# Graph network: time-encoded edge attention, node update, edge and node layers

A Trainium2 kernel in raw Bass, and a series of changes to it. Each change is traced through the code, then its result is given.

The kernel projects 6250 nodes into a transposed node table in groups of 512 columns, then passes over the edges in chunks of 1024 that cycle through seven buffer slots, each chunk serving a window of 80 destination nodes. In the attention pass TensorE transposes and multiplies into PSUM, VectorE builds phases, masks, running maxima and the accumulated sums in `acc`, and ScalarE computes sines and exponentials and keeps the maxima in `tops_so_far`. Further rounds move the windows when a chunk spans more nodes than one window holds. Later sections normalise the sums, update the nodes, and run the edge and node layers. Within a block the engines are ordered against each other by hand-written semaphores, most of them incremented by the producing instruction and many waited for with a count derived from the group or chunk number.

## The inputs

The reference program's inputs, by name, type and shape:

~~~text
x: float32 [6250, 128]
src: int32 [200000]
dst: int32 [200000]
edge_attr_32: float32 [200000, 32]
edge_weight: float32 [200000]
node_vec: float32 [6250]
L0_gnn_time_w: float32 [32]
L0_gnn_time_b: float32 [32]
L0_gnn_Wx: float32 [128, 128]
L0_gnn_bx: float32 [128]
L0_gnn_Wq: float32 [128, 128]
L0_gnn_bq: float32 [128]
L0_gnn_Wk: float32 [128, 128]
L0_gnn_bk: float32 [128]
L0_gnn_Wv: float32 [128, 128]
L0_gnn_bv: float32 [128]
L0_gnn_We: float32 [128, 64]
L0_gnn_W_ac: float32 [128, 128]
L0_gnn_b_ac: float32 [128]
L1_gnn_We1: float32 [256, 128]
L1_gnn_be1: float32 [128]
L1_gnn_We2: float32 [128, 128]
L1_gnn_be2: float32 [128]
L1_gnn_Wn1: float32 [256, 128]
L1_gnn_bn1: float32 [128]
L1_gnn_Wn2: float32 [128, 128]
L1_gnn_bn2: float32 [128]
~~~

## The kernel

This version passes the check below. Parts that the changes do not touch are left out, as marked.

~~~python
from contextlib import ExitStack
from math import pi
import concourse.bass as bass
from concourse import mybir
F32 = mybir.dt.float32
BF16 = mybir.dt.bfloat16
I32 = mybir.dt.int32
ALU = mybir.AluOpType
ACT = mybir.ActivationFunctionType
AX_X = mybir.AxisListType.X
P = 128
D = 128
FE = 32
J = 8
CH = P * J
HALF = CH // 2
W = 80
SLOTS = 7
G = 512
GB = G // P
ROW = 1 + D
A2 = 2 * FE + 1
NEVER = -1.0e30
LOW = -1.0e20
ROUND = 1.5 * 2.0**23
EPS = 1.0e-5
GAMMA = 0.1
def gnn_kernel(nc, x, src, dst, edge_attr, edge_weight, node_vec, time_w, time_b, Wx, bx, Wq, bq, Wk, bk,
               Wv, bv, We, W_ac, b_ac, We1, be1, We2, be2, Wn1, bn1, Wn2, bn2, out):
    N = x.shape[0]
    E = src.shape[0]
    NCH = -(-E // CH)
    LAST = E - CH
    DUP = NCH * CH - E
    SKIP = DUP // P
    TURNS = NCH // SLOTS
    NG = -(-(N + W) // G)
    NP = NG * G
    BLOCKS = NP // P
    FULL, REST = N // P, N % P
    ROUNDS = -(-N // W)
    SCALE = float(D) ** -0.5
    assert NCH % SLOTS == 0 and TURNS > 1 and REST and FULL // GB == NG - 1
    h_table = nc.dram_tensor("h_table", [NP, ROW], F32)
    qk_table = nc.dram_tensor("qk_table", [P, 2, NP], F32)
    hT_dram = nc.dram_tensor("hT_dram", [P, NP], F32)
    p_table = nc.dram_tensor("p_table", [NP, D], F32)
    r_table = nc.dram_tensor("r_table", [NP, D], F32)
    den_dram = nc.dram_tensor("den_dram", [2, NP], F32)
    start_dram = nc.dram_tensor("start_dram", [2, NCH], F32)
    with ExitStack() as whole:
        def sb(name, shape, dt=F32, ctx=whole):
            return ctx.enter_context(nc.sbuf_tensor(name, shape, dt))
        def sem(name, ctx=whole):
            return ctx.enter_context(nc.semaphore(name))
        def val(eng, v):
            return v if isinstance(v, int) else eng.snap(v)
        def again(eng, s, v):
            if not isinstance(v, int) or v > 0:
                eng.wait_ge(s, v)
        ident = sb("ident", [P, P])
        ones = sb("ones", [P, P])
        iota_row = sb("iota_row", [P, W])
        iota_b = sb("iota_b", [P, W], BF16)
        start_i = sb("start_i", [1, NCH], I32)
        start_b = sb("start_b", [P, NCH])
        span_i = sb("span_i", [1, 1], I32)
        wvT = sb("wvT", [P, D])
        we_bvT = sb("we_bvT", [A2, D])
        aT = sb("aT", [P, D])
        bac_c = sb("bac_c", [P, 1])
        tw_b = sb("tw_b", [P, FE])
        tb_b = sb("tb_b", [P, FE])
# ... lines 74 to 78 left out
        def early_sem(name):
            early_sems.append(sem(name, early))
            return early_sems[-1]
        def col(v):
            return v.rearrange("(p o) -> p o", o=1)
        def row(v):
            return v.rearrange("(o d) -> o d", o=1)
        def place(e, g, unit):
            return g * unit if isinstance(g, int) else e.snap(g * unit, min_val=0, max_val=(NG - 1) * unit)
        PEEL = 5
        assert (NG - PEEL) % 2 == 0 and NG > PEEL + 2
        def pipelined(e, *stages):
            most = max(lag for lag, _ in stages)
            assert most + 2 <= PEEL
            def apart(t):
                for lag, stage in stages:
                    if 0 <= t - lag < NG:
                        stage(t - lag, (t - lag) % 2)
            for t in range(PEEL):
                apart(t)
            with e.Fori(0, (NG - PEEL) // 2 - 1) as m:
                for t in (PEEL, PEEL + 1):
                    for lag, stage in stages:
                        stage(m * 2 + (t - lag), (t - lag) % 2)
            for t in range(NG - 2, NG + most):
                apart(t)
# ... lines 105 to 111 left out
        with ExitStack() as ctx:
# ... lines 113 to 128 left out
            CP = (NCH - 1) // 3
# ... lines 130 to 136 left out
            ps = [ctx.enter_context(nc.psum_tensor(f"psA{k}", [P, 512], F32)) for k in range(8)]
# ... lines 138 to 160 left out
            FIRST = 16 * 5
            LOADS = 16 * 11
# ... lines 163 to 203 left out
            def _(e):
# ... lines 205 to 232 left out
                for k, tile in enumerate((wq, wv, wac)):
                    e.transpose(p_w[:, k * P:(k + 1) * P], tile[:, :], ident[:, :])
                e.transpose(p_w2[0:2 * FE, 0:P], we_bk[:, 0:2 * FE], ident[:, :]).then_inc(w_turned, 1)
            @block.scalar
            def _(e):
                e.dma_start(dst_a[:, :, :], dst[0:3 * CP * CH].rearrange("(p k c) -> p k c", k=3, c=CH)).then_inc(dst_in, 16)
                e.dma_start(dst_z[:, :], row(dst[LAST:E])).then_inc(dst_in, 16)
                for tile, m in ((wq, Wq), (wk, Wk), (wv, Wv), (wac, W_ac)):
                    e.dma_start(tile[:, :], m).then_inc(loads, 16)
                e.dma_start(we_bk[:, 0:2 * FE], We).then_inc(loads, 16)
                with nc.allow_non_contiguous_dma(reason="bias columns, 128 numbers each"):
                    e.dma_start(we_bk[:, 2 * FE:A2], col(bk)).then_inc(loads, 16)
                    e.dma_start(bq_c[:, :], col(bq)).then_inc(loads, 16)
                    e.dma_start(bac_c[:, :], col(b_ac)).then_inc(loads, 16)
                e.dma_start(tw_raw[:, :], time_w.partition_broadcast(P)).then_inc(loads, 16)
                e.dma_start(tb_raw[:, :], time_b.partition_broadcast(P)).then_inc(loads, 16)
                e.dma_start(we_bvT[2 * FE:A2, :], row(bv)).then_inc(loads, 16)
                e.wait_ge(w_turned, 1)
                e.activation(wxT[:, :], p_w[:, 0:P], ACT.Copy).then_inc(w_copied, 1)
                e.activation(nv_cols[:, :], p_w[:, P:P + BLOCKS], ACT.Copy).then_inc(w_copied, 1)
                e.wait_ge(first_in, FIRST)
                def copy_x(g, k):
                    again(e, rows_full, val(e, g - 1))
                    e.wait_ge(xT_full, val(e, g + 1))
                    e.sem_inc(passed, 1)
                    e.activation(xT[k][:, :], p_xT[k][:, :], ACT.Copy).then_inc(xT_done, 1)
                def copy_h(g, k):
                    at = place(e, g, G)
                    e.wait_ge(hT_full, val(e, g + 1))
                    e.sem_inc(passed, 1)
                    e.activation(hT[:, bass.ds(at, G)], p_hT[k][:, :], ACT.Identity, bias=bx_c[:, 0:1]).then_inc(hT_done, 1)
                def store(g, k):
                    at, seen = val(e, g * G), val(e, g + 1)
                    e.wait_ge(rows_done, seen)
                    e.sem_inc(passed, 1)
                    e.dma_start(h_table[bass.ds(at, G), :].rearrange("(b p) d -> p b d", p=P), h_rows[k][:, :, :]).then_inc(h_out[k], 16)
                pipelined(e, (0, copy_x), (1, copy_h), (2, store))
                e.wait_ge(h_out[0], 16 * (NG - NG // 2))
                e.wait_ge(h_out[1], 16 * (NG // 2))
            @block.vector
            def _(e):
# ... lines 274 to 278 left out
                def copy_rows(g, k):
# ... lines 280 to 283 left out
                    e.tensor_tensor(h_rows[k][:, :, 1:ROW], p_rows[k][:, :].rearrange("p (b d) -> p b d", d=D),
                                    bx_b[:, :].unsqueeze(1).broadcast_to([P, GB, D]), ALU.add).then_inc(rows_done, 1)
                e.wait_ge(w_copied, 2)
                pipelined(e, (1, copy_rows))
                e.wait_ge(w_turned, 2)
                e.tensor_copy(wqT[:, :], p_w[:, 0:P])
                e.tensor_copy(wvT[:, :], p_w[:, P:2 * P])
                e.tensor_copy(we_bvT[0:2 * FE, :], p_w2[0:2 * FE, 0:P])
                e.tensor_tensor(dT[:, :], p_w[:, 2 * P:3 * P], wac[:, :], ALU.subtract).then_inc(w_copied, 1)
                e.wait_ge(w_copied, 3)
                e.scalar_tensor_tensor(out=aT[:, :], in0=ident[:, :], scalar=-GAMMA, in1=dT[:, :], op0=ALU.mult, op1=ALU.add)
                e.wait_ge(loads, LOADS)
                e.tensor_scalar(tw_b[:, :], tw_raw[:, :], 1.0 / (2.0 * pi), None, ALU.mult)
                e.tensor_scalar(tb_b[:, :], tb_raw[:, :], 1.0 / (2.0 * pi), 0.25, ALU.mult, ALU.add)
                e.tensor_copy(iota_b[:, :], iota_row[:, :])
                e.wait_ge(ends_in, 32)
                e.tensor_copy(start_i[:, :], ends_r[:, 0, :])
                e.tensor_tensor(span_r[:, :], ends_r[:, 1, :], ends_r[:, 0, :], ALU.subtract).then_inc(ends_done, 1)
                e.wait_ge(ends_done, 5)
                e.tensor_reduce(span_m[:, :], span_r[:, :], AX_X, ALU.max).then_inc(ends_done, 1)
                e.wait_ge(ends_done, 6)
                e.tensor_copy(span_i[:, :], span_m[:, :]).then_inc(ends_done, 1)
            steps.close()
        moved = sem("moved")
        back_in = sem("back_in")
        def move_windows():
            with ExitStack() as ctx:
                block = ctx.enter_context(nc.Block())
                @block.vector
                def _(e):
                    e.tensor_scalar(start_b[:, :], start_b[:, :], float(W), float(N), ALU.add, ALU.min).then_inc(moved, 1)
                    e.wait_ge(moved, 1)
                    e.tensor_copy(start_i[:, :], start_b[0:1, :]).then_inc(moved, 1)
                    e.wait_ge(moved, 2)
                    e.sem_clear(moved)
        def pick(e, index):
            return e.value_load(start_i[0:1, bass.ds(index, 1)], min_val=0, max_val=N)
        def shift(c, k):
            return c[0] + (c[1] + k) // SLOTS, (c[1] + k) % SLOTS
        def number(c):
            return c[0] * SLOTS + c[1]
        def is_last(c):
            return isinstance(c[0], int) and number(c) == NCH - 1
        def is_first(c):
            return isinstance(c[0], int) and number(c) == 0
        def gathered(c, r):
            skipped = 16 * SKIP if c[1] == SLOTS - 1 else 0
            return c[0] * (16 * J) + r * (TURNS * 16 * J - skipped) + (16 * J - (skipped if is_last(c) else 0))
        def chunks(e, run, apart_first=None):
            for u in range(SLOTS):
                (apart_first or run)((0, u))
# ... lines 335 to 339 left out
        with ExitStack() as ctx:
# ... lines 341 to 343 left out
            dst_c = [sb(f"dst_c{k}", [P, J], I32, ctx=ctx) for k in range(SLOTS)]
            when = [sb(f"when{k}", [P, J], ctx=ctx) for k in range(SLOTS)]
            feat = [sb(f"feat{k}", [P, J, FE], ctx=ctx) for k in range(SLOTS)]
            qk_win = [sb(f"qk_win{k}", [P, W], ctx=ctx) for k in range(SLOTS)]
            qk_two = [sb(f"qk_two{k}", [P, 2, W], ctx=ctx) for k in range(SLOTS)]
            top_d = [sb(f"top_d{k}", [W + 1, 2, W], ctx=ctx) for k in range(SLOTS)]
            gap = sb("gap", [P, J], ctx=ctx)
            dist = sb("dist", [P, J], ctx=ctx)
            turns_w = sb("turns_w", [P, J // 2, FE, 2], ctx=ctx)
            turns = sb("turns", [P, J // 2, FE, 2], ctx=ctx)
            turns_r = sb("turns_r", [P, J // 2, FE, 2], ctx=ctx)
            in_win = sb("in_win", [P, J], BF16, ctx=ctx)
            other = sb("other", [P, J, W], BF16, ctx=ctx)
            heT1 = sb("heT1", [P, CH], ctx=ctx)
            heT2 = sb("heT2", [P, HALF], ctx=ctx)
            score = sb("score", [P, J, W], ctx=ctx)
            top_j = sb("top_j", [P, W], ctx=ctx)
            top_n = sb("top_n", [W, 1], ctx=ctx)
            top = sb("top", [P, W], ctx=ctx)
            rise = sb("rise", [P, W], ctx=ctx)
            fade = sb("fade", [P, W], ctx=ctx)
            prob = sb("prob", [P, J, W], ctx=ctx)
            qT = [sb(f"qT{k}", [P, G], ctx=ctx) for k in range(2)]
            qk = [sb(f"qk{k}", [P, 2, G], ctx=ctx) for k in range(2)]
            p_turn = [ctx.enter_context(nc.psum_tensor(f"p_turn{k}", [P, 512], F32)) for k in range(4)]
            p_score = [ctx.enter_context(nc.psum_tensor(f"p_score{k}", [P, J // 2, W], F32)) for k in range(2)]
            p_sum = ctx.enter_context(nc.psum_tensor("p_sum", [P, 2, W], F32))
            p_small = ctx.enter_context(nc.psum_tensor("p_small", [P, P + 2 * W], F32))
            level = p_turn[3][:, 0:W]
            p_topT, p_tops = p_small[0:W, 0:P], p_small[:, P:P + 2 * W]
            p_top, p_qbk = p_small[:, P:P + W], p_small[:, P + W:P + 2 * W]
            loaded = [sem(f"loaded{k}") for k in range(SLOTS)]
            win_in = [early_sem(f"win_in{k}") for k in range(SLOTS)]
            rows_in = [sem(f"rows_in{k}") for k in range(SLOTS)]
            q_full = early_sem("q_full")
            q_done = early_sem("q_done")
            k1_full = early_sem("k1_full")
            k1_done = early_sem("k1_done")
# ... lines 382 to 405 left out
            below_done = sem("below_done")
            fade_done = sem("fade_done")
            prob_done = sem("prob_done")
            kept_top = sem("kept_top")
            faded = sem("faded")
            sum_full = sem("sum_full")
            added = sem("added")
            cut_done = sem("cut_done")
            ready = sem("ready")
            READY = 3 * SLOTS + 3
            with ExitStack() as c2:
                block = c2.enter_context(nc.Block())
                @block.gpsimd
                def _(e):
                    for k in range(SLOTS):
                        e.memset(rest[k][:, :, A2 - 1:A2, :], 1.0).then_inc(ready, 1)
                    for k in range(2):
                        e.memset(qk[k][:, 1, :], 0.0).then_inc(ready, 1)
                @block.vector
                def _(e):
                    e.memset(p_sum[:, :, :], 0.0).then_inc(ready, 1)
                    for k in range(SLOTS):
                        e.memset(qk_two[k][:, :, :], 0.0).then_inc(ready, 1)
                        e.memset(top_d[k][:, :, :], 0.0).then_inc(ready, 1)
            def layer0_round(r):
                at_first = isinstance(r, int)
                base = r * TURNS
                with ExitStack() as c2:
                    block = c2.enter_context(nc.Block())
                    def count(c):
                        return (c[0] + base) * SLOTS + c[1]
                    @block.sync
                    def _(e):
                        def store_qk(g, k):
                            at, seen = val(e, g * G), val(e, g + 1)
                            e.wait_ge(k1_done, seen)
                            e.wait_ge(k2_done, seen)
                            e.sem_inc(passed, 1)
                            e.dma_start(qk_table[:, :, bass.ds(at, G)], qk[k][:, :, :]).then_inc(qk_out[k], 16)
                        def load_window(c):
# ... lines 446 to 448 left out
                            for k in range(2):
                                e.dma_start(qk_two[u][k:P:2, k, :], qk_table[0:2 * FE, 1, bass.ds(start, W)]).then_inc(win_in[u], 16)
                            e.dma_start(top_d[u][W:W + 1, :, :], qk_table[2 * FE:A2, 1, bass.ds(start, W)].unsqueeze(1).broadcast_to([1, 2, W])).then_inc(win_in[u], 16)
                        def load_edges(c):
                            i, u = c
# ... lines 454 to 462 left out
                        def load(c):
                            load_edges(c)
                            load_window(c)
                        if at_first:
                            for u in range(SLOTS):
                                load_edges((0, u))
                            pipelined(e, (1, store_qk))
                            e.wait_ge(qk_out[0], 16 * (NG - NG // 2))
                            e.wait_ge(qk_out[1], 16 * (NG // 2))
                            e.wait_ge(ready, READY)
                            for u in range(SLOTS):
# ... lines 474 to 493 left out
                    def _(e):
# ... lines 495 to 523 left out
                        def turn_top(c):
                            n = count(c)
                            e.wait_ge(top_j_done, val(e, n + 1))
                            again(e, level_done, val(e, n))
                            e.transpose(p_topT, top_j[:, :], ident[:, :]).then_inc(topT_full, 1)
                        def spread_top(c):
                            e.wait_ge(top_d_done, val(e, count(c) + 1))
                            e.matmul(p_tops, ones[0:W + 1, :], top_d[c[1]][:, :, :], start=True, stop=True).then_inc(top_full, 1)
# ... lines 532 to 541 left out
                        def step(c):
                            if not is_last(c):
                                turn(shift(c, 1))
                            turn_top(c)
                            if not is_first(c):
                                sums(shift(c, -1))
                            spread_top(c)
                            if not is_last(c):
                                scores(shift(c, 1))
                        def make_q(g, k):
                            at = place(e, g, G)
                            again(e, q_done, val(e, g - 1))
                            e.matmul(p_turn[k][:, :], wqT[:, :], hT[:, bass.ds(at, G)], start=True, stop=True).then_inc(q_full, 1)
                        def make_qk(g, k):
                            before = val(e, g)
                            e.wait_ge(q_done, val(e, g + 1))
                            again(e, k1_done, before)
                            e.matmul(p_turn[2][:, :], wk[:, :], qT[k][:, :], start=True, stop=True).then_inc(k1_full, 1)
                            again(e, k2_done, before)
                            e.matmul(p_turn[3][0:A2, :], we_bk[:, :], qT[k][:, :], start=True, stop=True).then_inc(k2_full, 1)
                        e.wait_ge(ready, READY)
                        if at_first:
                            pipelined(e, (0, make_q), (1, make_qk))
                            e.wait_ge(k1_done, NG)
                            e.wait_ge(k2_done, NG)
                        turn((0, 0))
                        scores((0, 0))
# ... lines 569 to 571 left out
                    def _(e):
                        def times(c):
                            u = c[1]
                            e.wait_ge(phase_done, val(e, count(c) + 1))
                            e.sem_inc(passed, 1)
                            e.activation(rest[u][:, :, 0:FE, :], feat[u][:, :, :].rearrange("p (k q) f -> p k f q", q=2), ACT.Copy)
                            part = rest[u][:, :, FE:2 * FE, :]
                            e.activation(part, part, ACT.Sin, scale=-2.0 * pi).then_inc(he_done, 1)
                        def copy_turns(c):
                            n = count(c)
                            n0, n1 = val(e, n), val(e, n + 1)
                            for q in (2, 0, 1):
# ... lines 584 to 586 left out
                                to = heT2[:, :] if q == 2 else heT1[:, q * HALF:(q + 1) * HALF]
                                e.activation(to, p_turn[q][:, :], ACT.Copy).then_inc(turn_done[q], 1)
                        def exps(c):
                            n = count(c)
                            n0, n1 = val(e, n), val(e, n + 1)
                            start = pick(e, number(c))
                            e.wait_ge(below_done, n1)
                            e.sem_inc(passed, 1)
                            e.activation(prob[:, :, :], prob[:, :, :], ACT.Exp).then_inc(prob_done, 1)
                            again(e, faded, n0)
                            e.sem_inc(passed, 1)
                            e.activation(fade[:, :], rise[:, :], ACT.Exp).then_inc(fade_done, 1)
                            e.activation(tops_so_far[:, bass.ds(start, W)], top[:, :], ACT.Copy).then_inc(kept_top, 1)
                        def step(c):
                            if not is_last(c):
                                copy_turns(shift(c, 1))
                                if not is_last(shift(c, 1)):
                                    times(shift(c, 2))
                            exps(c)
                        def copy_q(g, k):
                            again(e, k2_full, val(e, g - 1))
                            e.wait_ge(q_full, val(e, g + 1))
                            e.sem_inc(passed, 1)
                            e.activation(qT[k][:, :], p_turn[k][:, :], ACT.Identity, bias=bq_c[:, 0:1]).then_inc(q_done, 1)
                        def copy_k2(g, k):
                            again(e, qk_out[k], val(e, (g - k) * 8))
                            e.wait_ge(k2_full, val(e, g + 1))
                            e.sem_inc(passed, 1)
                            e.activation(qk[k][0:A2, 1, :], p_turn[3][0:A2, :], ACT.Copy, scale=SCALE).then_inc(k2_done, 1)
                        e.wait_ge(ready, READY)
                        if at_first:
# ... lines 618 to 623 left out
                    def _(e):
                        def phases(c):
                            i, u = c
                            n1 = val(e, count(c) + 1)
                            e.wait_ge(rows_in[u], val(e, gathered(c, r)))
                            e.tensor_tensor(gap[:, :], he[u][:, :, 0:1].rearrange("p j o -> p (j o)"), when[u][:, :], ALU.subtract).then_inc(gap_done, 1)
                            e.wait_ge(gap_done, n1)
                            e.scalar_tensor_tensor(out=dist[:, :], in0=gap[:, :], scalar=-1.0, in1=gap[:, :], op0=ALU.mult,
                                                   op1=ALU.max).then_inc(dist_done, 1)
                            e.wait_ge(dist_done, n1)
                            e.tensor_tensor(turns_w[:, :, :, :], dist[:, :].rearrange("p (k q) -> p k q", q=2).unsqueeze(2).broadcast_to([P, J // 2, FE, 2]),
                                            tw_b[:, :].unsqueeze(1).unsqueeze(3).broadcast_to([P, J // 2, FE, 2]), ALU.mult).then_inc(turns_w_done, 1)
                            e.wait_ge(turns_w_done, n1)
                            e.tensor_tensor(turns[:, :, :, :], turns_w[:, :, :, :], tb_b[:, :].unsqueeze(1).unsqueeze(3).broadcast_to([P, J // 2, FE, 2]),
                                            ALU.add).then_inc(turns_done, 1)
                            e.wait_ge(turns_done, n1)
                            e.tensor_scalar(turns_r[:, :, :, :], turns[:, :, :, :], ROUND, None, ALU.add).then_inc(turns_r_done, 1)
                            e.wait_ge(turns_r_done, n1)
                            e.scalar_tensor_tensor(out=rest[u][:, :, FE:2 * FE, :], in0=turns_r[:, :, :, :], scalar=-ROUND,
                                                   in1=turns[:, :, :, :], op0=ALU.add, op1=ALU.subtract).then_inc(phase_done, 1)
                        def places(c):
                            i, u = c
                            n = count(c)
                            n0, n1 = val(e, n), val(e, n + 1)
                            e.wait_ge(loaded[u], val(e, (i + base) * 64 + 64))
                            if is_last(c):
                                e.memset(dst_c[u][:, 0:DUP // P], -1).then_inc(cut_done, 1)
                                e.memset(dst_c[u][0:DUP % P, DUP // P:DUP // P + 1], -1).then_inc(cut_done, 1)
                                e.wait_ge(cut_done, val(e, r * 2 + 2))
                            again(e, other_done, n0)
                            e.tensor_scalar(in_win[:, :], dst_c[u][:, :], start_b[:, bass.ds(number(c), 1)], None, ALU.subtract).then_inc(in_win_done, 1)
                        def others(c):
                            n = count(c)
                            n0, n1 = val(e, n), val(e, n + 1)
                            e.wait_ge(in_win_done, n1)
                            for h in range(2):
                                again(e, masked[h], n0)
                            e.tensor_tensor(other[:, :, :], in_win[:, :].unsqueeze(2).broadcast_to([P, J, W]),
                                            iota_b[:, :].unsqueeze(1).broadcast_to([P, J, W]), ALU.not_equal).then_inc(other_done, 1)
                        def masks(c):
                            n = count(c)
                            n1 = val(e, n + 1)
                            e.wait_ge(other_done, n1)
                            again(e, below_done, val(e, n))
                            for h in range(2):
                                e.wait_ge(score_full[h], n1)
                                e.scalar_tensor_tensor(out=score[:, 4 * h:4 * h + 4, :], in0=other[:, 4 * h:4 * h + 4, :], scalar=NEVER,
                                                       in1=p_score[h][:, :, :], op0=ALU.mult, op1=ALU.add).then_inc(masked[h], 1)
                            for h in range(2):
                                e.wait_ge(masked[h], n1)
                            e.tensor_reduce(top_j[:, :], score[:, :, :].rearrange("p j w -> p w j"), AX_X, ALU.max).then_inc(top_j_done, 1)
                        def tops_of_nodes(c):
                            e.wait_ge(topT_full, val(e, count(c) + 1))
                            e.tensor_reduce(top_n[:, :], p_topT, AX_X, ALU.max).then_inc(top_n_done, 1)
                        def diagonals(c):
                            e.wait_ge(top_n_done, val(e, count(c) + 1))
                            e.tensor_scalar(top_d[c[1]][0:W, 0, :], ident[0:W, 0:W], top_n[:, 0:1], None, ALU.mult).then_inc(top_d_done, 1)
                        starts = {}
                        def pick_start(c):
# ... lines 683 to 687 left out
                        def belows(c):
                            n = count(c)
                            n0, n1 = val(e, n), val(e, n + 1)
                            start = starts["now"]
                            again(e, kept_top, n0)
                            e.wait_ge(top_full, n1)
                            before = tops_so_far[:, bass.ds(start, W)]
                            e.tensor_tensor(top[:, :], before, p_top, ALU.max).then_inc(top_done, 1)
                            e.wait_ge(top_done, n1)
                            e.tensor_tensor(level, top[:, :], p_qbk, ALU.subtract).then_inc(level_done, 1)
                            e.tensor_tensor(rise[:, :], before, top[:, :], ALU.subtract).then_inc(rise_done, 1)
                            again(e, sum_full, n0)
                            e.wait_ge(level_done, n1)
                            e.tensor_tensor(prob[:, :, :], score[:, :, :], level.unsqueeze(1).broadcast_to([P, J, W]),
                                            ALU.subtract).then_inc(below_done, 1)
                        def add(c, start):
                            n = count(c)
                            n0, n1 = val(e, n), val(e, n + 1)
                            here = acc[:, :, bass.ds(start, W)]
                            again(e, added, n0)
                            e.wait_ge(fade_done, n1)
                            e.tensor_tensor(here, here, fade[:, :].unsqueeze(1).broadcast_to([P, 2, W]), ALU.mult).then_inc(faded, 1)
                            e.wait_ge(faded, n1)
                            e.wait_ge(sum_full, n1)
                            e.tensor_tensor(here, here, p_sum[:, :, :], ALU.add).then_inc(added, 1)
                        def step(c):
                            if not is_last(c):
                                places(shift(c, 1))
                            tops_of_nodes(c)
                            if not is_last(c):
                                others(shift(c, 1))
                            pick_start(c)
                            diagonals(c)
                            if not is_last(c) and not is_last(shift(c, 1)):
                                phases(shift(c, 2))
                            if not is_first(c):
                                add(shift(c, -1), starts["before"])
                            belows(c)
                            if not is_last(c):
                                masks(shift(c, 1))
                        def copy_k1(g, k):
                            again(e, qk_out[k], val(e, (g - k) * 8))
                            e.wait_ge(k1_full, val(e, g + 1))
                            e.tensor_scalar(qk[k][:, 0, :], p_turn[2][:, :], SCALE, None, ALU.mult).then_inc(k1_done, 1)
                        e.wait_ge(ready, READY)
                        if at_first:
                            pipelined(e, (1, copy_k1))
                            e.wait_ge(k2_done, NG)
                        phases((0, 0))
                        phases((0, 1))
                        places((0, 0))
                        others((0, 0))
                        masks((0, 0))
                        chunks(e, step)
                        add((TURNS - 1, SLOTS - 1), starts["now"])
            layer0_round(0)
            spread_out = nc.values_load(span_i[0:1, 0:1], min_val=0, max_val=N)
            with nc.If(spread_out >= W):
# ... lines 746 to 751 left out
                    def _(e):
                        e.dma_start(start_b[:, :], start_dram[0, :].partition_broadcast(P)).then_inc(back_in, 16)
                    @block.vector
                    def _(e):
                        e.wait_ge(back_in, 16)
                        e.tensor_copy(start_i[:, :], start_b[0:1, :])
# ... lines 758 to 760 left out
            def _(e):
                for used in early_sems:
                    e.sem_clear(used)
# ... lines 764 to 772 left out
        be2n = sb("be2n", [1, D])
        with ExitStack() as ctx:
            X = sb("X", [P, BLOCKS, D], ctx=ctx)
            we1 = sb("we1", [P, 2, D], ctx=ctx)
            we2 = sb("we2", [P, D], ctx=ctx)
            we2T = sb("we2T", [P, D], ctx=ctx)
            be2_c = sb("be2_c", [P, 1], ctx=ctx)
            be1_b = sb("be1_b", [P, D], ctx=ctx)
            nought = sb("nought", [P, G], ctx=ctx)
            den = sb("den", [BLOCKS, P], ctx=ctx)
            den_e = sb("den_e", [BLOCKS, P], ctx=ctx)
            rden = sb("rden", [BLOCKS, P], ctx=ctx)
            rden_b = [sb(f"rden_b{k}", [P, G], ctx=ctx) for k in range(2)]
            mean_v = sb("mean_v", [P, G], ctx=ctx)
            pre = sb("pre", [P, G], ctx=ctx)
            upd = sb("upd", [P, G], ctx=ctx)
            h2 = sb("h2", [P, G], ctx=ctx)
            outT = [sb(f"outT{k}", [P, G], ctx=ctx) for k in range(2)]
            y = [sb(f"y{k}", [P, GB, D], ctx=ctx) for k in range(2)]
# ... lines 792 to 794 left out
            rstd = sb("rstd", [P, GB], ctx=ctx)
            xn = [sb(f"xn{k}", [P, GB, D], ctx=ctx) for k in range(2)]
            x1T_g = [sb(f"x1T_g{k}", [P, G], ctx=ctx) for k in range(2)]
            p_rows = [sb(f"p_rows{k}", [P, GB, D], ctx=ctx) for k in range(2)]
            r_rows = [sb(f"r_rows{k}", [P, GB, D], ctx=ctx) for k in range(2)]
            ps = [ctx.enter_context(nc.psum_tensor(f"psC{k}", [P, 512], F32)) for k in range(8)]
            p_val, p_anti, p_out, p_x1, p_p, p_r, p_w, _ = ps
            names = ("val_full anti_full den_done rden_done cleared mean_done pre_done upd_done h2_done outT_done out_full "
                     "y_done stats_done mv_done root_done rstd_done xn_done x1_full x1T_done p_full r_full p_done "
                     "r_done kept").split()
            s = {n: sem(n) for n in names}
            loads = sem("loads_c")
            x_zero = sem("x_zero_c")
            x_in = sem("x_in_c")
            den_io = sem("den_io")
            rden_in = [sem(f"rden_in{k}") for k in range(2)]
            w_full = sem("w_full_c")
            w_done = sem("w_done_c")
            p_out_d = [sem(f"p_out_d{k}") for k in range(2)]
# ... lines 814 to 817 left out
            def _(e):
                e.dma_start(den_dram[0:1, :], acc[2 * FE:A2, 1, :]).then_inc(den_io, 16)
                e.wait_ge(den_io, 16)
                e.dma_start(den[:, :], den_dram[0, :].rearrange("(b p) -> b p", p=P)).then_inc(den_io, 16)
# ... lines 822 to 838 left out
                def load_rden(g, k):
                    at = val(e, g * G)
                    again(e, s["mean_done"], val(e, g - 1))
                    e.sem_inc(passed, 1)
                    e.dma_start(rden_b[k][:, :], den_dram[1, bass.ds(at, G)].partition_broadcast(P)).then_inc(rden_in[k], 16)
                def store(g, k):
# ... lines 845 to 847 left out
                    e.dma_start(p_table[bass.ds(at, G), :].rearrange("(b p) d -> p b d", p=P), p_rows[k][:, :, :]).then_inc(p_out_d[k], 16)
                    e.wait_ge(s["r_done"], seen)
                    e.sem_inc(passed, 1)
                    e.dma_start(r_table[bass.ds(at, G), :].rearrange("(b p) d -> p b d", p=P), r_rows[k][:, :, :]).then_inc(r_out_d[k], 16)
                def load_ahead(g, k):
                    if not (isinstance(g, int) and g + 2 >= NG):
                        load_rden(g + 2, k)
# ... lines 855 to 857 left out
                for out_d in (p_out_d, r_out_d):
                    e.wait_ge(out_d[0], 16 * (NG - NG // 2))
                    e.wait_ge(out_d[1], 16 * (NG // 2))
            @block.gpsimd
            def _(e):
                e.memset(X[:, FULL:BLOCKS, :], 0.0).then_inc(x_zero, 1)
                e.memset(nought[:, :], 0.0).then_inc(x_zero, 1)
                def clear(g, k):
                    at = place(e, g, G)
                    e.wait_ge(s["val_full"], val(e, g + 1))
                    e.sem_inc(passed, 1)
                    e.tensor_copy(acc[:, 0, bass.ds(at, G)], nought[:, :]).then_inc(s["cleared"], 1)
                def keep(g, k):
# ... lines 871 to 875 left out
                    e.sem_inc(passed, 1)
                    e.tensor_copy(x1T[:, bass.ds(at, G)], x1T_g[k][:, :]).then_inc(s["kept"], 1)
                e.wait_ge(x_zero, 2)
                pipelined(e, (3, keep), (1, clear))
# ... lines 880 to 924 left out
                def outs(g, k):
                    e.wait_ge(s["h2_done"], val(e, g + 1))
                    again(e, s["out_full"], val(e, g - 1))
                    e.sem_inc(passed, 1)
                    e.activation(outT[k][:, :], h2[:, :], ACT.Tanh).then_inc(s["outT_done"], 1)
                def roots(g, k):
                    e.wait_ge(s["mv_done"], val(e, g + 1))
                    again(e, s["rstd_done"], val(e, g - 1))
                    e.sem_inc(passed, 1)
                    e.activation(std[k][:, :], mv[k][:, :, 1:2].rearrange("p b o -> p (b o)"), ACT.Sqrt, bias=eps_c[:, 0:1]).then_inc(s["root_done"], 1)
# ... lines 935 to 940 left out
                def copy_p(g, k):
                    e.wait_ge(s["p_full"], val(e, g + 1))
                    again(e, p_out_d[k], val(e, (g - k) * 8))
                    e.sem_inc(passed, 1)
                    e.activation(p_rows[k][:, :, :], p_p[:, :].rearrange("p (b d) -> p b d", d=D), ACT.Copy).then_inc(s["p_done"], 1)
                pipelined(e, (2, roots), (3, copy_x1), (0, update), (0, outs), (3, copy_p))
            @block.vector
            def _(e):
                def pres(g, k):
                    n0, n1 = val(e, g), val(e, g + 1)
                    e.wait_ge(rden_in[k], val(e, (g - k) * 8 + 16))
                    e.wait_ge(s["val_full"], n1)
                    e.tensor_tensor(mean_v[:, :], p_val[:, :], rden_b[k][:, :], ALU.mult).then_inc(s["mean_done"], 1)
                    e.wait_ge(s["mean_done"], n1)
                    e.wait_ge(s["anti_full"], n1)
                    again(e, s["upd_done"], n0)
                    e.tensor_tensor(pre[:, :], p_anti[:, :], mean_v[:, :], ALU.add).then_inc(s["pre_done"], 1)
                def add_update(g, k):
                    at = place(e, g, G)
                    n0, n1 = val(e, g), val(e, g + 1)
                    e.wait_ge(s["upd_done"], n1)
                    again(e, s["outT_done"], n0)
                    e.tensor_tensor(h2[:, :], hT[:, bass.ds(at, G)], upd[:, :], ALU.add).then_inc(s["h2_done"], 1)
                def moments(g, k):
                    blk = place(e, g, GB)
# ... lines 966 to 993 left out
                def copy_r(g, k):
                    e.wait_ge(s["r_full"], val(e, g + 1))
                    again(e, r_out_d[k], val(e, (g - k) * 8))
                    e.tensor_tensor(r_rows[k][:, :, :], p_r[:, :].rearrange("p (b d) -> p b d", d=D),
                                    be1_b[:, :].unsqueeze(1).broadcast_to([P, GB, D]), ALU.add).then_inc(s["r_done"], 1)
# ... lines 999 to 1008 left out
        with ExitStack() as ctx:
# ... lines 1010 to 1016 left out
            p_hot = [ctx.enter_context(nc.psum_tensor(f"p_hot{k}", [P, 512], F32)) for k in range(2)]
            p_edge = [ctx.enter_context(nc.psum_tensor(f"p_edge{k}", [P, 4, D], F32)) for k in range(2)]
            p_sum = ctx.enter_context(nc.psum_tensor("p_sum1", [P, 2, W], F32))
            p_iota = ctx.enter_context(nc.psum_tensor("p_iota", [P, W], F32))
# ... lines 1021 to 1039 left out
                    def count(c):
                        return (c[0] + base) * SLOTS + c[1]
# ... lines 1042 to 1104 left out
                        def step(c):
                            if not is_last(c):
                                turn_hot(shift(c, 1))
                            if not is_first(c):
                                sums(shift(c, -1))
                            if not is_last(c):
                                edges(shift(c, 1))
# ... lines 1112 to 1130 left out
                        def step(c):
                            if not is_last(c):
                                copy_hot(shift(c, 1))
                            relus(c)
# ... lines 1135 to 1160 left out
                        def add(c):
                            n = count(c)
                            n0, n1 = val(e, n), val(e, n + 1)
                            start = pick(e, number(c))
                            again(e, added, n0)
                            again(e, added2, n1)
                            e.wait_ge(sum_full, n1)
                            here = acc[:, 0, bass.ds(start, W)]
                            e.tensor_tensor(here, here, p_sum[:, 0, :], ALU.add).then_inc(added, 1)
                            here = acc[0:1, 1, bass.ds(start, W)]
                            e.tensor_tensor(here, here, p_sum[0:1, 1, :], ALU.add).then_inc(added2, 1)
                        def step(c):
                            if not is_last(c):
                                hots(shift(c, 1))
                            boths(c)
                            if not is_first(c):
                                add(shift(c, -1))
# ... lines 1178 to 1193 left out
        with ExitStack() as ctx:
# ... lines 1195 to 1202 left out
            ps = [ctx.enter_context(nc.psum_tensor(f"psE{k}", [P, 512], F32)) for k in range(4)]
# ... lines 1204 to 1238 left out
                def relus(g, k):
                    again(e, s["mesh_full"], val(e, g - 1))
                    e.wait_ge(s["hid_full"], val(e, g + 1))
                    e.sem_inc(passed, 1)
                    e.activation(hid[k][:, :], p_hid[k][:, :], ACT.Relu, bias=bn1_c[:, 0:1]).then_inc(s["hid_done"], 1)
                def roots(g, k):
                    e.wait_ge(s["mv_done"], val(e, g + 1))
                    again(e, s["rstd_done"], val(e, g))
                    e.sem_inc(passed, 1)
                    e.activation(std[:, :], mv[:, :, 1:2].rearrange("p b o -> p (b o)"), ACT.Sqrt, bias=eps_c[:, 0:1]).then_inc(s["root_done"], 1)
# ... lines 1249 to 1284 left out
_INS = ["x", "src", "dst", "edge_attr_32", "edge_weight", "node_vec", "L0_gnn_time_w", "L0_gnn_time_b", "L0_gnn_Wx",
# ... lines 1286 to 1288 left out
_OUTS = [((6250, 128), "float32")]
def kernel(**inputs):
# ... lines 1291 to 1296 left out
    for name in _INS:
        a = _np.ascontiguousarray(inputs[name])
        arrays[f"in_{name}_dram"] = a
        args.append(nc.dram_tensor(f"in_{name}_dram", a.shape, _mybir.dt.from_np(a.dtype), kind="ExternalInput").ap())
    for i, (shape, dtype) in enumerate(_OUTS):
        dt = _mybir.dt.from_np(_np.dtype(dtype))
        args.append(nc.dram_tensor(f"out_{i}_dram", shape, dt, kind="ExternalOutput").ap())
# ... lines 1304 to 1307 left out
~~~

## The check

Each version is built for the chip and then run in the instruction-level simulator with its race detector on. The run must end, and the outputs must be finite and agree with the reference within bounds. A version can fail by a data race (a PSUM bank conflict among them), a semaphore race, a deadlock, NaN or inf, wrong values, a read of memory that it has not written, or a refusal by the build. The simulator fills memory that was never written with NaN and refuses most reads of bytes that still belong to an earlier tile.

## Change 1, to the kernel above

~~~diff
--- before.py
+++ after.py
@@ -732,7 +732,6 @@
                         e.wait_ge(ready, READY)
                         if at_first:
                             pipelined(e, (1, copy_k1))
-                            e.wait_ge(k2_done, NG)
                         phases((0, 0))
                         phases((0, 1))
                         places((0, 0))
@@ -779,6 +778,7 @@
             be2_c = sb("be2_c", [P, 1], ctx=ctx)
             be1_b = sb("be1_b", [P, D], ctx=ctx)
             nought = sb("nought", [P, G], ctx=ctx)
+            bn2_h = sb("bn2_h", [P, D], ctx=ctx)
             den = sb("den", [BLOCKS, P], ctx=ctx)
             den_e = sb("den_e", [BLOCKS, P], ctx=ctx)
             rden = sb("rden", [BLOCKS, P], ctx=ctx)
@@ -801,7 +801,7 @@
             p_val, p_anti, p_out, p_x1, p_p, p_r, p_w, _ = ps
             names = ("val_full anti_full den_done rden_done cleared mean_done pre_done upd_done h2_done outT_done out_full "
                      "y_done stats_done mv_done root_done rstd_done xn_done x1_full x1T_done p_full r_full p_done "
-                     "r_done kept").split()
+                     "r_done kept rows_kept").split()
             s = {n: sem(n) for n in names}
             loads = sem("loads_c")
             x_zero = sem("x_zero_c")
~~~

The change drops VectorE's `e.wait_ge(k2_done, NG)` before the first `phases`, and in a later section declares a buffer `bn2_h` and a semaphore `rows_kept`. Two things are to be checked: whether VectorE's first write of `level` into `p_turn[3]` is ordered after `copy_k2`'s last read of that bank, and whether `bn2_h` and `rows_kept` fit in the SBUF and semaphores that are free there.

On ScalarE `copy_k2` reads `p_turn[3][0:A2, :]` and raises `k2_done` once for each of NG = 13 groups. TensorE keeps its own `e.wait_ge(k2_done, NG)` in front of `turn((0, 0))`, so the matmul in `spread_top`, which raises `top_full`, starts after the thirteenth copy has completed. VectorE writes `level` only in `belows`, behind `e.wait_ge(top_full, n1)`. The first write therefore follows the last read by way of TensorE, and `phases`, `places`, `others` and `masks` in front of it use no part of `p_turn[3]`.

`bn2_h` takes 128 × 4 = 512 bytes per partition. The printed buffers of its section add up to about 68 KiB, and four planes of NP = 6656 numbers (`hT`, two in `acc`, `x1_rows`) to 104 KiB. With `bn2_h` that is near 173 KiB, under the 208 KiB or so that the Trainium skill's SBUF page calls usable. `rows_kept` brings the semaphores declared in print so far to 71 of the 256 on the core, of which some are reserved. Small shared buffers and the lines left out add to these totals, so the counts show room without proving the fit. The diff gives neither name an instruction, so no access is added.

Verdict: it passes the check.

Result: the version passed the check.

## Change 2, to the kernel above

~~~diff
--- before.py
+++ after.py
@@ -61,7 +61,6 @@
         ident = sb("ident", [P, P])
         ones = sb("ones", [P, P])
         iota_row = sb("iota_row", [P, W])
-        iota_b = sb("iota_b", [P, W], BF16)
         start_i = sb("start_i", [1, NCH], I32)
         start_b = sb("start_b", [P, NCH])
         span_i = sb("span_i", [1, 1], I32)
@@ -295,7 +294,6 @@
                 e.wait_ge(loads, LOADS)
                 e.tensor_scalar(tw_b[:, :], tw_raw[:, :], 1.0 / (2.0 * pi), None, ALU.mult)
                 e.tensor_scalar(tb_b[:, :], tb_raw[:, :], 1.0 / (2.0 * pi), 0.25, ALU.mult, ALU.add)
-                e.tensor_copy(iota_b[:, :], iota_row[:, :])
                 e.wait_ge(ends_in, 32)
                 e.tensor_copy(start_i[:, :], ends_r[:, 0, :])
                 e.tensor_tensor(span_r[:, :], ends_r[:, 1, :], ends_r[:, 0, :], ALU.subtract).then_inc(ends_done, 1)
@@ -350,7 +348,6 @@
             gap = sb("gap", [P, J], ctx=ctx)
             dist = sb("dist", [P, J], ctx=ctx)
             turns_w = sb("turns_w", [P, J // 2, FE, 2], ctx=ctx)
-            turns = sb("turns", [P, J // 2, FE, 2], ctx=ctx)
             turns_r = sb("turns_r", [P, J // 2, FE, 2], ctx=ctx)
             in_win = sb("in_win", [P, J], BF16, ctx=ctx)
             other = sb("other", [P, J, W], BF16, ctx=ctx)
@@ -369,7 +366,9 @@
             p_score = [ctx.enter_context(nc.psum_tensor(f"p_score{k}", [P, J // 2, W], F32)) for k in range(2)]
             p_sum = ctx.enter_context(nc.psum_tensor("p_sum", [P, 2, W], F32))
             p_small = ctx.enter_context(nc.psum_tensor("p_small", [P, P + 2 * W], F32))
-            level = p_turn[3][:, 0:W]
+            level, p_iota0 = (p_turn[3][:, k * W:(k + 1) * W] for k in range(2))
+            p_tw, p_tb = (p_turn[3][:, 2 * W + k * FE:2 * W + (k + 1) * FE] for k in range(2))
+            turns = p_turn[3][:, 512 - J * FE:512].rearrange("p (k f q) -> p k f q", f=FE, q=2)
             p_topT, p_tops = p_small[0:W, 0:P], p_small[:, P:P + 2 * W]
             p_top, p_qbk = p_small[:, P:P + W], p_small[:, P + W:P + 2 * W]
             loaded = [sem(f"loaded{k}") for k in range(SLOTS)]
@@ -412,6 +411,7 @@
             added = sem("added")
             cut_done = sem("cut_done")
             ready = sem("ready")
+            fixed = sem("fixed")
             READY = 3 * SLOTS + 3
             with ExitStack() as c2:
                 block = c2.enter_context(nc.Block())
@@ -632,15 +632,15 @@
                                                    op1=ALU.max).then_inc(dist_done, 1)
                             e.wait_ge(dist_done, n1)
                             e.tensor_tensor(turns_w[:, :, :, :], dist[:, :].rearrange("p (k q) -> p k q", q=2).unsqueeze(2).broadcast_to([P, J // 2, FE, 2]),
-                                            tw_b[:, :].unsqueeze(1).unsqueeze(3).broadcast_to([P, J // 2, FE, 2]), ALU.mult).then_inc(turns_w_done, 1)
+                                            p_tw.unsqueeze(1).unsqueeze(3).broadcast_to([P, J // 2, FE, 2]), ALU.mult).then_inc(turns_w_done, 1)
                             e.wait_ge(turns_w_done, n1)
-                            e.tensor_tensor(turns[:, :, :, :], turns_w[:, :, :, :], tb_b[:, :].unsqueeze(1).unsqueeze(3).broadcast_to([P, J // 2, FE, 2]),
+                            e.tensor_tensor(turns, turns_w[:, :, :, :], p_tb.unsqueeze(1).unsqueeze(3).broadcast_to([P, J // 2, FE, 2]),
                                             ALU.add).then_inc(turns_done, 1)
                             e.wait_ge(turns_done, n1)
-                            e.tensor_scalar(turns_r[:, :, :, :], turns[:, :, :, :], ROUND, None, ALU.add).then_inc(turns_r_done, 1)
+                            e.tensor_scalar(turns_r[:, :, :, :], turns, ROUND, None, ALU.add).then_inc(turns_r_done, 1)
                             e.wait_ge(turns_r_done, n1)
                             e.scalar_tensor_tensor(out=rest[u][:, :, FE:2 * FE, :], in0=turns_r[:, :, :, :], scalar=-ROUND,
-                                                   in1=turns[:, :, :, :], op0=ALU.add, op1=ALU.subtract).then_inc(phase_done, 1)
+                                                   in1=turns, op0=ALU.add, op1=ALU.subtract).then_inc(phase_done, 1)
                         def places(c):
                             i, u = c
                             n = count(c)
@@ -659,7 +659,7 @@
                             for h in range(2):
                                 again(e, masked[h], n0)
                             e.tensor_tensor(other[:, :, :], in_win[:, :].unsqueeze(2).broadcast_to([P, J, W]),
-                                            iota_b[:, :].unsqueeze(1).broadcast_to([P, J, W]), ALU.not_equal).then_inc(other_done, 1)
+                                            p_iota0.unsqueeze(1).broadcast_to([P, J, W]), ALU.not_equal).then_inc(other_done, 1)
                         def masks(c):
                             n = count(c)
                             n1 = val(e, n + 1)
@@ -698,7 +698,7 @@
                             e.tensor_tensor(rise[:, :], before, top[:, :], ALU.subtract).then_inc(rise_done, 1)
                             again(e, sum_full, n0)
                             e.wait_ge(level_done, n1)
-                            e.tensor_tensor(prob[:, :, :], score[:, :, :], level.unsqueeze(1).broadcast_to([P, J, W]),
+                            e.tensor_tensor(prob[:, :, :], score[:, :, :], level[:, :].unsqueeze(1).broadcast_to([P, J, W]),
                                             ALU.subtract).then_inc(below_done, 1)
                         def add(c, start):
                             n = count(c)
@@ -732,7 +732,6 @@
                         e.wait_ge(ready, READY)
                         if at_first:
                             pipelined(e, (1, copy_k1))
-                            e.wait_ge(k2_done, NG)
                         phases((0, 0))
                         phases((0, 1))
                         places((0, 0))
@@ -779,6 +778,7 @@
             be2_c = sb("be2_c", [P, 1], ctx=ctx)
             be1_b = sb("be1_b", [P, D], ctx=ctx)
             nought = sb("nought", [P, G], ctx=ctx)
+            bn2_h = sb("bn2_h", [P, D], ctx=ctx)
             den = sb("den", [BLOCKS, P], ctx=ctx)
             den_e = sb("den_e", [BLOCKS, P], ctx=ctx)
             rden = sb("rden", [BLOCKS, P], ctx=ctx)
~~~

The change moves `turns` into `p_turn[3]`, reads constants there through `p_iota0`, `p_tw` and `p_tb`, removes `iota_b` and VectorE's `k2_done` wait, and declares `fixed` and `bn2_h`. Two things are to be checked: whether the first write of `turns` follows `copy_k2`'s last read of `p_turn[3]`, and whether `p_iota0`, `p_tw` and `p_tb` hold the iota and time constants when `others` and `phases` read them.

After `pipelined(e, (1, copy_k1))` VectorE enters `phases((0, 0))`. Its waits ahead of the write of `turns` are on `rows_in[u]`, `gap_done`, `dist_done` and `turns_w_done`. None of them counts `copy_k2`, and the diff deletes `e.wait_ge(k2_done, NG)`. The write has lost the line that ordered it after ScalarE's reads, which is one fault. The instruction in front of it in the queue, which computes `turns_w`, already reads `p_tw` from that bank, also without that order, and the second fault stands in that read, in front of the write.

`p_tw` is columns 160 to 191 of `p_turn[3]` on all 128 partitions. The bank's writer up to there is `e.matmul(p_turn[3][0:A2, :], we_bk[:, :], qT[k][:, :], start=True, stop=True)`, and A2 = 65 covers partitions 0 to 64 only. The diff copies neither `iota_row`, `tw_b` nor `tb_b` into the new slices, and nothing in it raises `fixed`.

Partitions 65 to 127 still hold bytes of the first section's `psA` tensors, so the simulator refuses the read. Partitions 0 to 64 hold products of `make_qk`, so a chip would compute wrong phases too.

Verdict: it reads memory that it has not written, or goes out of bounds.

Result: the version read memory that it had not written, or went out of bounds.

~~~text
RuntimeError: Attempt to read data for psum tensor p_turn3 (id: 12) accessed memory that's potentially conflicting with
  - psA3 (line 136, 
~~~

## Change 3, to the kernel above

~~~diff
--- before.py
+++ after.py
@@ -61,7 +61,6 @@
         ident = sb("ident", [P, P])
         ones = sb("ones", [P, P])
         iota_row = sb("iota_row", [P, W])
-        iota_b = sb("iota_b", [P, W], BF16)
         start_i = sb("start_i", [1, NCH], I32)
         start_b = sb("start_b", [P, NCH])
         span_i = sb("span_i", [1, 1], I32)
@@ -295,7 +294,6 @@
                 e.wait_ge(loads, LOADS)
                 e.tensor_scalar(tw_b[:, :], tw_raw[:, :], 1.0 / (2.0 * pi), None, ALU.mult)
                 e.tensor_scalar(tb_b[:, :], tb_raw[:, :], 1.0 / (2.0 * pi), 0.25, ALU.mult, ALU.add)
-                e.tensor_copy(iota_b[:, :], iota_row[:, :])
                 e.wait_ge(ends_in, 32)
                 e.tensor_copy(start_i[:, :], ends_r[:, 0, :])
                 e.tensor_tensor(span_r[:, :], ends_r[:, 1, :], ends_r[:, 0, :], ALU.subtract).then_inc(ends_done, 1)
@@ -350,7 +348,6 @@
             gap = sb("gap", [P, J], ctx=ctx)
             dist = sb("dist", [P, J], ctx=ctx)
             turns_w = sb("turns_w", [P, J // 2, FE, 2], ctx=ctx)
-            turns = sb("turns", [P, J // 2, FE, 2], ctx=ctx)
             turns_r = sb("turns_r", [P, J // 2, FE, 2], ctx=ctx)
             in_win = sb("in_win", [P, J], BF16, ctx=ctx)
             other = sb("other", [P, J, W], BF16, ctx=ctx)
@@ -369,7 +366,9 @@
             p_score = [ctx.enter_context(nc.psum_tensor(f"p_score{k}", [P, J // 2, W], F32)) for k in range(2)]
             p_sum = ctx.enter_context(nc.psum_tensor("p_sum", [P, 2, W], F32))
             p_small = ctx.enter_context(nc.psum_tensor("p_small", [P, P + 2 * W], F32))
-            level = p_turn[3][:, 0:W]
+            level, p_iota0 = (p_turn[3][:, k * W:(k + 1) * W] for k in range(2))
+            p_tw, p_tb = (p_turn[3][:, 2 * W + k * FE:2 * W + (k + 1) * FE] for k in range(2))
+            turns = p_turn[3][:, 512 - J * FE:512].rearrange("p (k f q) -> p k f q", f=FE, q=2)
             p_topT, p_tops = p_small[0:W, 0:P], p_small[:, P:P + 2 * W]
             p_top, p_qbk = p_small[:, P:P + W], p_small[:, P + W:P + 2 * W]
             loaded = [sem(f"loaded{k}") for k in range(SLOTS)]
@@ -412,6 +411,7 @@
             added = sem("added")
             cut_done = sem("cut_done")
             ready = sem("ready")
+            fixed = sem("fixed")
             READY = 3 * SLOTS + 3
             with ExitStack() as c2:
                 block = c2.enter_context(nc.Block())
@@ -659,7 +659,7 @@
                             for h in range(2):
                                 again(e, masked[h], n0)
                             e.tensor_tensor(other[:, :, :], in_win[:, :].unsqueeze(2).broadcast_to([P, J, W]),
-                                            iota_b[:, :].unsqueeze(1).broadcast_to([P, J, W]), ALU.not_equal).then_inc(other_done, 1)
+                                            p_iota0.unsqueeze(1).broadcast_to([P, J, W]), ALU.not_equal).then_inc(other_done, 1)
                         def masks(c):
                             n = count(c)
                             n1 = val(e, n + 1)
@@ -733,6 +733,10 @@
                         if at_first:
                             pipelined(e, (1, copy_k1))
                             e.wait_ge(k2_done, NG)
+                            e.tensor_copy(p_iota0, iota_row[:, :]).then_inc(fixed, 1)
+                            e.tensor_copy(p_tw, tw_b[:, :]).then_inc(fixed, 1)
+                            e.tensor_copy(p_tb, tb_b[:, :]).then_inc(fixed, 1)
+                            e.wait_ge(fixed, 3)
                         phases((0, 0))
                         phases((0, 1))
                         places((0, 0))
~~~

The change replaces `iota_b` by `p_iota0` in `p_turn[3]`, places `turns` in that bank, and copies `p_iota0`, `p_tw` and `p_tb` there once, counted by `fixed`. Two things are to be checked: whether those copies and `turns` come after every matmul into and `copy_k2` read of `p_turn[3]`, and whether `p_iota0` keeps its values through every round beside `level` and `turns`.

`make_qk` writes `p_turn[3]` on TensorE, and `copy_k2` waits for `k2_full` at g + 1 before it reads the bank and raises `k2_done`. VectorE's three copies stand behind `e.wait_ge(k2_done, NG)`, so all 13 matmuls and all 13 reads have completed by then. Each copy fills all 128 partitions, including the 63 beyond A2 = 65 that the matmuls never reach. `e.wait_ge(fixed, 3)` then holds `phases((0, 0))`, and with it the first write of `turns`, behind the three copies. ScalarE's `copy_turns` later goes through `q in (2, 0, 1)`, which leaves this bank alone.

The bank divides into `level` at columns 0 to 79, `p_iota0` at 80 to 159, `p_tw` and `p_tb` at 160 to 223, and `turns` at 512 − 256 = 256 to 511. VectorE's repeated writes of `level` and `turns` therefore miss `p_iota0`.

`p_turn` is held by `ctx`, which stays open around every `layer0_round`, so the values written under `at_first` serve later rounds. `others` takes `in_win` from SBUF and only `p_iota0` from PSUM.

Verdict: it passes the check.

Result: the version passed the check.

## Change 4, on top of change 3

~~~diff
--- before.py
+++ after.py
@@ -632,15 +632,15 @@
                                                    op1=ALU.max).then_inc(dist_done, 1)
                             e.wait_ge(dist_done, n1)
                             e.tensor_tensor(turns_w[:, :, :, :], dist[:, :].rearrange("p (k q) -> p k q", q=2).unsqueeze(2).broadcast_to([P, J // 2, FE, 2]),
-                                            tw_b[:, :].unsqueeze(1).unsqueeze(3).broadcast_to([P, J // 2, FE, 2]), ALU.mult).then_inc(turns_w_done, 1)
+                                            p_tw.unsqueeze(1).unsqueeze(3).broadcast_to([P, J // 2, FE, 2]), ALU.mult).then_inc(turns_w_done, 1)
                             e.wait_ge(turns_w_done, n1)
-                            e.tensor_tensor(turns[:, :, :, :], turns_w[:, :, :, :], tb_b[:, :].unsqueeze(1).unsqueeze(3).broadcast_to([P, J // 2, FE, 2]),
+                            e.tensor_tensor(turns, turns_w[:, :, :, :], p_tb.unsqueeze(1).unsqueeze(3).broadcast_to([P, J // 2, FE, 2]),
                                             ALU.add).then_inc(turns_done, 1)
                             e.wait_ge(turns_done, n1)
-                            e.tensor_scalar(turns_r[:, :, :, :], turns[:, :, :, :], ROUND, None, ALU.add).then_inc(turns_r_done, 1)
+                            e.tensor_scalar(turns_r[:, :, :, :], turns, ROUND, None, ALU.add).then_inc(turns_r_done, 1)
                             e.wait_ge(turns_r_done, n1)
                             e.scalar_tensor_tensor(out=rest[u][:, :, FE:2 * FE, :], in0=turns_r[:, :, :, :], scalar=-ROUND,
-                                                   in1=turns[:, :, :, :], op0=ALU.add, op1=ALU.subtract).then_inc(phase_done, 1)
+                                                   in1=turns, op0=ALU.add, op1=ALU.subtract).then_inc(phase_done, 1)
                         def places(c):
                             i, u = c
                             n = count(c)
~~~

The change makes `phases` read the time constants from `p_tw` and `p_tb` in PSUM instead of `tw_b` and `tb_b`, and writes `turns` without the full slice. Two things are to be checked: whether `p_tw` and `p_tb` hold those constants at every call of `phases`, in every round, and whether each VectorE instruction there takes at most one tensor input from PSUM.

In the version it starts from, VectorE copies `tw_b` to `p_tw` at columns 160 to 191 and `tb_b` to `p_tb` at 192 to 223 of `p_turn[3]`, on all 128 partitions. Those copies follow `e.wait_ge(k2_done, NG)`, so the 13 matmuls and `copy_k2` reads of the bank are over, and `e.wait_ge(fixed, 3)` completes them before `phases((0, 0))`. Later writes go to `level` at 0 to 79 and `turns` at 256 to 511, both by VectorE. `ctx` keeps `p_turn` through every `layer0_round`, so rounds without `at_first` read the same constants. ScalarE's `copy_turns` uses `q in (2, 0, 1)` and `fade` is in SBUF, so neither meets VectorE in this bank.

The Trainium skill's PSUM page allows a VectorE instruction one tensor input from PSUM. `turns_w` takes `dist` from SBUF and `p_tw`. The write of `turns` takes `turns_w` from SBUF and `p_tb`. `turns_r` takes `turns` alone. The last instruction takes `turns_r` from SBUF and `turns`. Each has exactly one, and `turns_done` still separates the write of `turns` from its reads.

Verdict: it passes the check.

Result: the version passed the check.
